# A change to a kernel

A Trainium2 kernel in raw Bass. Each change is traced through the code before it is run; then its result is given, and at the end why.

## The inputs

From the reference program:

~~~python
kernel_name = 'mk_adaln_attn_ffn_d2_seqx_r8_00ec2e'
~~~

The reference program's inputs, by name, type and shape:

~~~text
x: float32 [4, 256, 256]
fside_BxSxS_0: float32 [4, 256, 256]
cond_512: float32 [4, 64]
L0_cond_w: float32 [256]
L0_cond_u: float32 [256]
L0_attn_Wq: float32 [256, 256]
L0_attn_bq: float32 [256]
L0_attn_Wk: float32 [256, 256]
L0_attn_bk: float32 [256]
L0_attn_Wv: float32 [256, 256]
L0_attn_bv: float32 [256]
L0_attn_Wo: float32 [256, 256]
L0_attn_bo: float32 [256]
L0_cond2_w: float32 [256]
L0_cond2_u: float32 [256]
L0_ffn_W1: float32 [1024, 256]
L0_ffn_b1: float32 [1024]
L0_ffn_W2: float32 [256, 1024]
L0_ffn_b2: float32 [256]
L1_cond_w: float32 [256]
L1_cond_u: float32 [256]
L1_attn_Wq: float32 [256, 256]
L1_attn_Wk: float32 [256, 256]
L1_attn_Wv: float32 [256, 256]
L1_attn_Wb: float32 [256, 16]
L1_attn_bb: float32 [16]
L1_attn_Wo: float32 [256, 256]
L1_cond2_w: float32 [256]
L1_cond2_u: float32 [256]
L1_ffn_wg: float32 [256, 8]
L1_ffn_fc1_w: float32 [8, 256, 1024]
L1_ffn_fc1_b: float32 [8, 1024]
L1_ffn_fc2_w: float32 [8, 1024, 256]
L1_ffn_fc2_b: float32 [8, 256]
~~~

## The kernel

This version passes the check below. Parts that the changes do not touch are left out, as marked.

~~~python
from contextlib import ExitStack
import numpy as np
import concourse.bass as bass
from concourse import mybir
F32 = mybir.dt.float32
F32R = mybir.dt.float32r
BF16 = mybir.dt.bfloat16
I32 = mybir.dt.int32
ALU = mybir.AluOpType
ACT = mybir.ActivationFunctionType
AX = mybir.AxisListType
P = 128
B, T, D = 4, 256, 256
N = B * T
CT = D // P
H = 16
HD = D // H
HALF = HD // 2
QT = T // P
VW = HD + 1
NW = 2
NV = 3
GH = 4
NG = H // GH
GHS = (4, 2)
NGS = tuple(H // g for g in GHS)
HID = 1024
MT = HID // P
E = 8
CAP = 2 * N // E
TD = 64
NT = N // P
BLK = 32
NB = P // BLK
NS = T // BLK
HQ = 4
Q4 = H // HQ
QP = Q4 // 2
KG = 5
KP = 4
NK = 3
VB = Q4 * HD + Q4
RUNS_Q = ((0, 1), (0, 2), (1, 3), (0, 1))
RUNS_K = ((0, 2), (0, 2), (0, 1), (2, 3))
SROWS = sum(hi - lo for lo, hi in RUNS_Q) * HD
MROWS = SROWS + 2
MASKED = -1e30
NO_KEY = 1e20
TWO_BF16_ONES = float(np.array([0x3F803F80], np.uint32).view(np.float32)[0])
EXP30 = float(np.exp(np.float32(30.0)))
ROUND = 12582912.0
QMAX = 7.0
THRESHOLD = 0.05
SCORE_SCALE = 1.0 / HD ** 0.5
PRODUCTS = ((0, 0), (0, 1), (1, 0))
RINGS = {
    ("proj", 0): ("big", ("act", "dve")), ("proj", 1): ("mid", ("dve",)), ("vproj", None): ("mid", ("act", "dve")),
    ("scores", 0): ("big", ("dve",)), ("scores", 1): ("mid", ("dve",)),
    ("probs", 0): ("big", ("act",)), ("probs", 1): ("mid", ("act",)),
    ("kscores", None): ("mid", ("act",)), ("kdiag", None): ("mid", ("act",)), ("kprobs", None): ("mid", ("act",)),
    ("pv", 0): ("big", ("act",)), ("pv", 1): ("mid", ("act",)),
    ("otr", 0): ("big", ("dve",)), ("otr", 1): ("mid", ("dve",)),
    ("oT", 0): ("big", ("act",)), ("oT", 1): ("mid", ("act",)),
    ("wo", 0): ("big", ("dve",)), ("wo", 1): ("mid", ("dve",)),
    ("fc1", None): ("big", ("act",)), ("fc2", None): ("big", ("act",)),
    ("ytok", None): ("big", ("act",)), ("xtok", None): ("big", ("dve",)), ("dispT", None): ("small", ("dve",)),
    ("up", None): ("big", ("dve",)), ("down", None): ("small", ("dve",)),
    ("max", None): ("small", ("act",)), ("kmax", None): ("small", ("act",)),
    ("solve", None): ("small", ("dve",)),
    ("route", None): ("small", ("dve",)), ("rank", None): ("small", ("dve",)),
}
BANKS = {"big": ((0, 1, 2), (3, 4, 5)), "mid": ((0, 1), (2, 3)), "small": ((6,), (7,))}
def ring_of(step):
    if (step[0], None) in RINGS:
        return RINGS[step[0], None]
    return RINGS.get((step[0], step[1] if len(step) > 1 else None))
def group_blocks(g):
    return {0: (7,), 1: (0, 6), 2: (1, 5), 3: (2, 4), 4: (3,)}[g]
def later_blocks(g):
    return {0: (0,), 1: (1, 6), 2: (2, 5), 3: (3, 4)}[g]
def spread(chain, ahead):
    o = []
    for i, unit in enumerate(chain):
        o += [unit] + ahead[i * len(ahead) // len(chain):(i + 1) * len(ahead) // len(chain)]
    return o
def first_layer():
    units = [(0, 2), (1, 0), (0, 3), (1, 1), (2, 0), (2, 1), (1, 2), (3, 0), (2, 2), (1, 3), (3, 1), (2, 3), (3, 2), (3, 3)]
    stream = [("wkv", *units[0])]
    for i, unit in enumerate(units):
        stream += [("wkv", *units[i + 1])] if i + 1 < len(units) else []
        stream += [("back", *unit), ("weigh", *unit)]
    stream = iter(stream)
    order, vector = [], []
    def both(*steps):
        order.extend(steps)
        vector.extend(steps)
    def others(*steps):
        order.extend(steps)
    def vec(*steps):
        vector.extend(steps)
    def recur(n=1):
        for _ in range(n):
            step = next(stream)
            both(step)
            if step[0] == "wkv":
                both(("scale", *step[1:]))
    both(("keys", 0), ("values", 0), ("wkv", 0, 0), ("scale", 0, 0), ("keys", 1), ("back", 0, 0), ("weigh", 0, 0), ("gate", 0, 0))
    others(("proj", 0, 0))
    both(("values", 1), ("wkv", 0, 1), ("scale", 0, 1), ("back", 0, 1))
    vec(("proj", 0, 0))
    both(("split", 0, 0), ("weigh", 0, 1), ("gate", 0, 1))
    others(("proj", 0, 1))
    both(("keys", 2), ("keys", 3), ("values", 2))
    recur(1)
    vec(("proj", 0, 1))
    both(("values", 3), ("largest", 0), ("split", 0, 1), ("scores", 0, 0, 0), ("largest", 1), ("scores", 0, 0, 1))
    recur(2)
    both(("scores", 0, 0, 2), ("limit", 0), ("scores", 0, 0, 3), ("minus", 0, 0), ("max", 0, 0))
    recur(1)
    both(("ternary", 0), ("limit", 1))
    recur(1)
    both(("ternary", 1))
    for b in range(B):
        nxt, third, last = b + 1 < B, b + 2 < B, b - 1
        both(("probs", 0, b, 0))
        if nxt:
            both(("scores", 0, b + 1, 0))
        if b:
            both(("oT", 0, last))
        recur()
        both(("probs", 0, b, 1))
        if nxt:
            both(("scores", 0, b + 1, 1))
        if b:
            others(("wo", 0, last))
        recur()
        if b:
            vec(("wo", 0, last))
            both(("gate", 1, last))
        both(("probs", 0, b, 2))
        if nxt:
            both(("scores", 0, b + 1, 2))
        if third:
            both(("gate", 0, b + 2))
        recur()
        both(("probs", 0, b, 3))
        if nxt:
            both(("scores", 0, b + 1, 3), ("minus", 0, b + 1))
        if third:
            others(("proj", 0, b + 2))
        recur()
        if b:
            others(("fc1", last, 0), ("fc1", last, 1))
        if nxt:
            others(("max", 0, b + 1))
        if b == 0:
            both(("alpha", 0), ("alpha", 1))
        recur()
        if third:
            vec(("proj", 0, b + 2))
        both(("pv", 0, b))
        recur()
        if third:
            both(("split", 0, b + 2))
        if b:
            others(("fc2", last))
        others(("otr", 0, b))
        recur()
        if b:
            vec(("fc2", last))
        vec(("otr", 0, b))
        recur()
    last = B - 1
    both(("oT", 0, last))
    recur()
    both(("wo", 0, last), ("gate", 1, last))
    others(("fc1", last, 0), ("fc1", last, 1), ("fc2", last))
    for step in stream:
        both(step)
        if step[0] == "wkv":
            both(("scale", *step[1:]))
    vec(("fc2", last))
    both(("quant",))
    return order, vector
def make_order():
    def groups(kind, layer, b):
        n = {"kscores": KG, "kprobs": KP}.get(kind, NGS[layer])
        return [(kind, layer, b, j) for j in range(n)]
    o = first_layer()[0]
    def keys_then_queries(b):
        return [("proj", 1, b, 1), ("split", 1, b, 1), ("proj", 1, b, 0), ("split", 1, b, 0)]
    o += [("requant", 0), ("gate", 2, 0)] + keys_then_queries(0) + [("qload", 0), ("vproj", 0), ("requant", 1), ("gate", 2, 1)]
    o += keys_then_queries(1) + [("qload", 1), ("vproj", 1), ("requant", 2), ("requant", 3), ("gate", 2, 2)]
    o += groups("kscores", 1, 0) + [("kmax", 1, 0)] + groups("scores", 1, 0)[:4] + [("kdiag", 0), ("den", 0), ("blocks", 0)]
    o += groups("kprobs", 1, 0) + groups("scores", 1, 0)[4:] + [("minus", 1, 0), ("max", 1, 0)]
    o += groups("kscores", 1, 1) + [("kmax", 1, 1)] + keys_then_queries(2)
    o += groups("probs", 1, 0) + [("qload", 2), ("kdiag", 1)] + groups("kprobs", 1, 1) + [("vproj", 2)]
    def one_each(steps):
        return [[step] for step in steps]
    def queries(b):
        return one_each(groups("scores", 1, b)) + [[("minus", 1, b), ("max", 1, b)]]
    def out(b):
        return [[("oT", 1, b)], [("wo", 1, b), ("gate", 3, b)]]
    p1, p2, p3 = (one_each(groups("probs", 1, b)) for b in range(1, B))
    ahead = [queries(1) + one_each(groups("kscores", 1, 2)) + [[("kmax", 1, 2)], [("gate", 2, 3)], [("proj", 1, 3, 1), ("split", 1, 3, 1)],
                                                             [("proj", 1, 3, 0), ("split", 1, 3, 0)], [("vproj", 3)], [("kdiag", 2)]],
             [[("otr", 1, 0)]] + p1[:3] + [[("oT", 1, 0)]] + p1[3:6] + out(0)[1:] + p1[6:] + [[("qload", 3)]]
             + one_each(groups("kscores", 1, 3)) + [[("kmax", 1, 3)]] + queries(2)[:4] + [[("kdiag", 3)]] + queries(2)[4:],
             [[("otr", 1, 1)]] + p2[:3] + [[("oT", 1, 1)]] + p2[3:6] + out(1)[1:] + p2[6:] + queries(3),
             [[("otr", 1, 2)]] + p3[:3] + [[("oT", 1, 2)]] + p3[3:6] + out(2)[1:] + p3[6:]]
    for b in range(B):
        solve = [[("inverse", b)] + ([("den", b + 1), ("blocks", b + 1)] if b + 1 < B else []) + [("solve", b, 0, 0), ("solve", b, 0, 1)]]
# ... lines 213 to 215 left out
        if b + 2 < B:
            o += groups("kprobs", 1, b + 2)[:3]
        o += [("pv", 1, b)]
        if b + 2 < B:
            o += groups("kprobs", 1, b + 2)[3:]
    o += [("otr", 1, B - 1)] + sum(out(B - 1), [])
    o += [("route",)] + [("ytok", i) for i in range(B)] + [("choice", 0), ("rank", 0), ("choice", 1), ("rank", 1)]
    o += [("xtok", i) for i in range(B)]
# ... lines 224 to 231 left out
ORDER = make_order()
def lag(order):
    o, held, solving = [], [], False
    for step in order:
        chain = step[0] in ("inverse", "update", "solve", "den", "blocks")
        if step[0] == "inverse":
            solving = True
        if solving and not chain:
            if step[0:2] == ("gate", 2):
                o.append(step)
                continue
            if step[0] == "minus" or step[0] == "kscores" and step[3] == KG - 1:
                o += held + [step]
                held = []
                continue
            if ring_of(step) and any(ring_of(h) for h in held):
                o += held
                held = []
            held.append(step)
            continue
        o.append(step)
        if step[0] == "solve" and step[2] == NS - 1 or not solving:
            solving = solving and step[-1] == 0
        if step[0] in ("update", "solve") and step[-1] == 1 or not solving:
            o += held
            held = []
    return o + held
DVE_ORDER = lag(first_layer()[1] + ORDER[len(first_layer()[0]):])
assert all([s for s in DVE_ORDER if s[0] == k] == [s for s in ORDER if s[0] == k]
           for k in ("wkv", "weigh", "gate", "minus", "otr", "wo", "proj", "split", "scores"))
def count_rings():
    seen = {r: 0 for r in BANKS}
    freed = {(r, s, e): 0 for r in BANKS for s in range(2) for e in ("act", "dve")}
    last = {}
    out = {}
    for step in ORDER:
        use = ring_of(step)
        if use is None:
            continue
        ring, engines = use
        n = seen[ring]
        slot = n % 2
        before = {}
        for bank in BANKS[ring][slot]:
            before.update(last.get(bank, {}))
        seen[ring] += 1
        after = {}
        for e in engines:
            freed[ring, slot, e] += 1
            after[e] = freed[ring, slot, e]
        for bank in BANKS[ring][slot]:
            last[bank] = {(ring, slot, e): after[e] for e in engines}
        out[step] = (ring, slot, n, before, after)
    return out
USE = count_rings()
NUMBER = {}
for _step in ORDER:
    NUMBER[_step] = sum(1 for s in NUMBER if s[0] == _step[0])
CONSTS = {"ident": P, "tri": P, "ones": P, "cos": T, "sin": CT * T, "masks": 4 * P, "rev": E,
          "trash": 2 * NT}
CONST_W = sum(CONSTS.values())
CONST_AT = {}
# ... lines 294 to 297 left out
COLS = {"w": 4 * CT, "u": 4 * CT, "bq": CT, "bk": CT, "bo": CT, "b1": MT, "b2": CT, "fb1": E * MT}
COL_W = sum(COLS.values())
COL_AT = {}
# ... lines 301 to 304 left out
PARTS_W = 2 * 2 * (CT * HID + MT * D + MT * CAP + CT * CAP)
def program(nc, d):
    with ExitStack() as ctx:
        def sem(name):
            return ctx.enter_context(nc.semaphore(name))
        words = (nc.sbuf_usable_end - nc.sbuf_base) // 4 - 16
        with nc.sbuf_tensor("arena", [P, words], F32) as arena:
            pass
        ctx.enter_context(nc.sbuf_tensor("below_parts", [P, words - PARTS_W], F32))
        psum = ctx.enter_context(nc.psum_tensor("psum", [P, 8, 512], F32))
        top = [0]
        def take(n, at=None):
            if at is None:
                at, top[0] = top[0], top[0] + n
                assert top[0] <= words, (top[0], words)
            return arena[:, at:at + n]
        def v3(ap, a):
            return ap.rearrange("p (a b) -> p a b", a=a)
# ... lines 323 to 329 left out
        QK, KQ, QK_STRICT, KQ_STRICT = range(4)
        tf = take(4 * B)
        dec = take(4 * CT * B)
        back = take(4 * CT * B)
        bvb = take(D)
        bbb = take(Q4)
        small = take(80)
        xT = v3(take(CT * N), CT)
        G = [v3(take(CT * N), CT) for _ in range(2)]
        wq, wk, wo = (v3(take(CT * D), CT) for _ in range(3))
        wvb_flat = take(CT * HQ * VB)
        wv = v3(wvb_flat[:, 0:CT * D], CT)
        wvb = wvb_flat.rearrange("p (c q n) -> p c q n", c=CT, q=HQ)
        wgate = v3(wvb_flat[:, 0:CT * E], CT)
        th = v3(take(CT * T), CT)
        cond = v3(th[:, 0, :], B)
        r1 = top[0]
        stack = {}
        for name in ("q", "k", "kq"):
            for par in (1, 0) if name == "kq" else (0, 1):
                stack[name, par] = take(H * T // 2).bitcast(BF16).rearrange("p (h t) -> p h t", h=H)
        part = take(2 * 3 * CT * T // 2).bitcast(BF16).rearrange("p (o a c) -> p o a c", o=2, a=3)
        qf = v3(take(2 * CT * T), 2)
        vflat = [take(QT * H * VW + 32 - VW) for _ in range(NV)]
        uflat = take(QT * H * VW + 32 - VW)
        vaug = [f[:, 0:QT * H * VW].rearrange("p (t h e) -> p t h e", t=QT, h=H) for f in vflat]
        uaug = uflat[:, 0:QT * H * VW].rearrange("p (t h e) -> p t h e", t=QT, h=H)
        vz = [f[:, 0:NS * Q4 * HD].rearrange("p (s q e) -> p s q e", s=NS, q=Q4) for f in vflat]
        prob = take(H * (T + P)).rearrange("p (h t) -> p h t", h=H)
        otok = v3(take(QT * D), QT)
        oT = v3(take(CT * T), CT)
        mnegs = {k: take(QT * H) for k in ("max", "kmax")}
        mparts = {k: take(QT * H).bitcast(BF16) for k in ("max", "kmax")}
        mT = [take(P // 2).bitcast(BF16) for _ in range(2)]
        rec = take(QT * H)
        r2 = top[0]
        fsT, ek, ekv = (v3(take(CT * N), CT) for _ in range(3))
        scans = [[v3(take(CT * T), CT) for _ in range(4)] for _ in range(2)]
        euks = [v3(take(CT * T), CT) for _ in range(2)]
        w1 = v3(take(CT * HID), CT)
        w2 = v3(take(MT * D), MT)
        e_end = top[0]
        top[0] = r2
        later = [[take(Q4 * (T - (s + 1) * BLK)).rearrange("p (q i) -> p q i", q=Q4) for s in range(NS - 1)]
                 for _ in range(2)]
        ublk = take(NS * Q4 * BLK).rearrange("p (s q e) -> p s q e", s=NS, q=Q4)
        diag = take(BLK * BLK)
        blkA = take(BLK * BLK)
        blkX = take(BLK * BLK)
        blkT = take(BLK * BLK // 4)
        invT = [take(BLK * BLK) for _ in range(2)]
        cT = take(BLK)
        beta = [take(NS * Q4) for _ in range(2)]
# ... lines 383 to 389 left out
        def oraw(layer, b):
            return v3(oraw0 if layer == 0 else invT[b % 2], 4)
        top_all = top[0]
        top[0] = r1
        fcw = [(v3(take(CT * HID), CT), v3(take(MT * D), MT)) for _ in range(NW)]
        b2b = v3(G[0].rearrange("p a b -> p (a b)"), E)
        ytok_flat = take(NT * D)
        ytok = v3(ytok_flat, NT)
        xtok = v3(take(NT * D), NT)
        dtok = [v3(ytok_flat[:, i * 2 * D:(i + 1) * 2 * D], 2) for i in range(2)]
        eo = [v3(ytok_flat[:, i * 2 * D:(i + 1) * 2 * D], 2) for i in range(2, 4)]
        got = [v3(fcw[0][i].rearrange("p a b -> p (a b)"), NT) for i in range(2)]
        outt = v3(fcw[1][0].rearrange("p a b -> p (a b)"), NT)
        rt = take(24 * NT * E)
        idx = take(4 * NT).bitcast(I32)
        assert top[0] <= words - PARTS_W, (top[0], words, PARTS_W, r1)
        top[0] = max(top[0], top_all)
        def parts_of(name, rows, n):
            return [[ctx.enter_context(nc.sbuf_tensor(f"{name}_{which}_parts{i}", [P, rows, n], F32R))
                     for which in ("first", "second")] for i in range(2)]
        w_parts = [parts_of("fc1", CT, HID), parts_of("fc2", MT, D)]
        h_parts = parts_of("hidden", MT, CAP)
        d_parts = parts_of("input", CT, CAP)
        rows_order = [s for s in ORDER if s[0] in ("max", "kmax")]
        tern_flat = take(CT * HID, at=r1 + 4 * (H * T // 2))
        oraw0 = take(QT * H * 32, at=r1 + 5 * (H * T // 2))
        zero = oraw0[:, 0:D]
        hid = v3(tern_flat, MT)
        ffn = [v3(f[:, 0:CT * T], CT) for f in (take(CT * T, at=r1 + 5 * (H * T // 2) + QT * H * 32), vflat[1], vflat[2],
                                                otok.rearrange("p t c -> p (t c)"))]
        def tern_tmp(i):
            return v3(tern_flat, (CT, MT)[i])
        def tern_part(i, k):
            return small[:, 8 + 3 * i + k:9 + 3 * i + k]
        def limit(i, k):
            return small[:, 24 + 2 * i + k:25 + 2 * i + k]
        def x_count(g, b):
            return (g - 1) * B + b + 1
        def stack_of(name, layer, b):
            return b % (NK if layer and name == "k" else 2)
        def stack_count(name, layer, b):
            loads = [(l, i) for l in range(layer + 1) for i in range(B) if (l, i) <= (layer, b) and (l or name != "kq")
                     and stack_of(name, l, i) == stack_of(name, layer, b)]
            return 16 * len(RUNS_Q) * len(loads)
        def row_count(name, layer, b):
            n = b // 2 + 1
            if layer and name == "q":
                n += B // 2
            return 16 * n * (1 if name == "q" else HQ)
        R = {}
        rt_at = [0]
        def ra(n):
            rt_at[0] += n
            return rt[:, rt_at[0] - n:rt_at[0]]
        for k in ("logit", "exp", "score", "score2", "t1"):
            R[k] = ra(NT * E)
        for k in ("oh", "pre"):
            R[k] = [ra(NT * E) for _ in range(2)]
        for k in ("mx", "sum", "rec"):
            R[k] = ra(NT)
        for k in ("m", "key", "gate", "pos", "valid", "slot", "tmp", "base"):
            R[k] = [ra(NT) for _ in range(2)]
        idx_s = [idx[:, s * NT:(s + 1) * NT] for s in range(2)]
        idx_g = [idx[:, (2 + s) * NT:(3 + s) * NT] for s in range(2)]
        def big(slot, bank):
            return psum[:, 3 * slot + bank, :]
        def wide(slot):
            return psum[:, 3 * slot:3 * slot + 2, :]
        def pair(slot):
            return psum[:, 2 * slot:2 * slot + 2, :]
        def two(layer, slot):
            return pair(slot) if layer else wide(slot)
        def one(layer, slot):
            return two(layer, slot)[:, 0, :]
        def heads_of(layer, slot):
            if layer:
                return (pair(slot)[:, 0, :].rearrange("p (h t) -> p h t", h=GHS[1]),
                        pair(slot)[:, 1, 0:GHS[1] * P].rearrange("p (h t) -> p h t", h=GHS[1]))
            return (wide(slot).rearrange("p a (h t) -> p (a h) t", h=2),
                    big(slot, 2).rearrange("p (h t) -> p h t", h=GH))
        def block_cols(slot, most, n):
            at = 0 if n == most else 2 * most
            return pair(slot)[:, :, at:at + 2 * n].rearrange("p a (q n) -> p a q n", q=QP)
        def score_cols(slot, g, s):
            return block_cols(slot, T - g * BLK, (s + 1) * BLK)
        def later_cols(slot, g, s):
            return block_cols(slot, T - (g + 1) * BLK, T - (s + 1) * BLK)
        def acc(half):
            return psum[:, 4 + half, :].rearrange("p (q i) -> p q i", q=QP)
        def single(slot):
            return psum[:, 6 + slot, :]
# ... lines 481 to 508 left out
        tern_abs = sem("ternary_absolute")
        tern_cnt = sem("ternary_counts")
        tern_lim = sem("ternary_limits")
        tern_above = sem("ternary_excess_sums")
# ... lines 513 to 539 left out
        HALVES = [slice(i * H // 2, (i + 1) * H // 2) for i in range(2)]
        def bt(b):
            return slice(b * T, (b + 1) * T)
        def wait_done(eng, step, by):
            ring, slot, n, before, after = USE[step]
            eng.wait_ge(freed[ring, slot, by], after[by])
        def wait_pe(eng, step):
            eng.wait_ge(written[USE[step][0]], USE[step][2] + 1)
        Z_PER_B = 2 * (NS - 1)
        def z_count(b, s, half):
            return Z_PER_B * b + 2 * (s - 1) + half + 1
        def upd_count(b, s, half):
            return Z_PER_B * b + 2 * s + half + 1
        @block.sync
        def _(sp):
# ... lines 555 to 560 left out
            for w_, n_ in ((wq, "wq0"), (wk, "wk0"), (wv, "wv0"), (wo, "wo0")):
                sp.dma_start(w_, d[n_]).then_inc(loaded["att0"], 16)
            sp.dma_start(bvb, d["bv"].rearrange("(o c) -> o c", o=1).to_broadcast([P, D])).then_inc(loaded["att0"], 16)
            for hh in range(HQ):
# ... lines 565 to 571 left out
            def load_expert(e):
                for i in range(2):
                    if e >= NW:
                        sp.wait_ge(w_second[i], e - NW + 1)
                    sp.dma_start(fcw[e % NW][i], d[("fc1", "fc2")[i]][e]).then_inc(w_loaded[e % NW], 16)
            def load_dispatched(e):
                if e >= 2:
                    wait_pe(sp, ("dispT", e - 2))
                sp.dma_start(dtok[e % 2], d["disp"][e * CAP:(e + 1) * CAP, :].rearrange("(s p) c -> p s c", p=P)
                             ).then_inc(dtok_loaded[e % 2], 16)
            def load_stack(name, layer, b, i, runs):
                at = stack_of(name, layer, b)
                rows = d["parts"][layer * B + b, i].rearrange("a c (e h) t -> (a c e) h t", h=H)
                r = 0
                for lo, hi in runs:
                    sp.dma_start(stack[name, at][r:r + (hi - lo) * HD, :, :], rows[lo * HD:hi * HD, :, :]
                                 ).then_inc(stacked[name, at], 16)
                    r += (hi - lo) * HD
            for step in ORDER:
# ... lines 591 to 639 left out
                elif kind == "solve" and step[3] == 1:
# ... lines 641 to 644 left out
                    if b and s == 0:
                        wait_pe(sp, ("pv", 1, b - 1))
                    for hh in range(HQ):
                        sp.dma_start(uaug[r * BLK:(r + 1) * BLK, t, hh * Q4:(hh + 1) * Q4, 0:HD], ublk[hh * BLK:(hh + 1) * BLK, s, :, 0:HD]
                                     ).then_inc(u_moved, 16)
                elif kind == "route":
                    sp.wait_ge(gated, NUMBER["gate", 3, B - 1] + 1)
                    for e in range(NW):
                        load_expert(e)
# ... lines 654 to 676 left out
        def _(pe):
            def acquire(step):
                ring, slot, n, before, after = USE[step]
                for key in before:
                    pe.wait_ge(freed[key], before[key])
                return slot
            def mm(out, lhsT, rhs, start=True, stop=True):
                return nc.tensor.matmul(out, lhsT, rhs, start=start, stop=stop)
            def wrote(step, ins):
                ins.then_inc(written[USE[step][0]], 1)
            count = {}
            for step in ORDER:
# ... lines 689 to 691 left out
                if kind == "proj":
                    layer, b = step[1:3]
                    g = 0 if layer == 0 else 2
                    pe.wait_ge(gated, NUMBER["gate", g, b] + 1)
                    if b == 0:
                        pe.wait_ge(loaded[f"att{layer}"], 16 * (5 if layer == 0 else 3))
# ... lines 698 to 824 left out
                elif kind == "pv":
                    _, layer, b = step
                    wait_done(pe, ("probs", layer, b, NGS[layer] - 1), "act")
                    if layer == 0:
                        wait_done(pe, ("proj", 0, b), "dve")
                        val = vflat[b % NV]
                    else:
# ... lines 832 to 840 left out
                elif kind == "otr":
                    _, layer, b = step
                    wait_done(pe, ("pv", layer, b), "act")
                    slot = acquire(step)
                    raw = oraw(layer, b)
# ... lines 846 to 850 left out
                elif kind == "oT":
                    _, layer, b = step
                    wait_done(pe, ("otr", layer, b), "dve")
                    slot = acquire(step)
                    out = v3(one(layer, slot), CT)
# ... lines 856 to 870 left out
                elif kind == "fc1":
                    _, b, half = step
                    if i == 0:
                        pe.wait_ge(tern_ready, 2)
                    pe.wait_ge(gated, NUMBER["gate", 1, b] + 1)
                    slot = acquire(step)
                    out = wide(slot).rearrange("p a (m t) -> p (a m) t", m=2)
# ... lines 878 to 923 left out
                elif kind == "route":
                    pe.wait_ge(gated, NUMBER["gate", 3, B - 1] + 1)
                    slot = acquire(step)
                    wg = wgate
# ... lines 928 to 990 left out
        def _(act):
            own = [0]
            def step_(ins):
                own[0] += 1
                ins.then_inc(act_own, 1)
            def settle():
                act.wait_ge(act_own, own[0])
            def filled(step):
                wait_pe(act, step)
                return USE[step][1]
            def give_back(step, ins):
                ins.then_inc(freed[USE[step][0], USE[step][1], "act"], 1)
            A = nc.scalar.activation
            act.wait_ge(exps_ready, 1)
            A(tf[:, B:2 * B], tf[:, 0:B], ACT.Exp, scale=-1.0).then_inc(ek_ready, 1)
            act.wait_ge(loaded["columns"], 16)
            A(small[:, 0:4 * CT], col["w"], ACT.Exp).then_inc(ek_ready, 1)
            for step in ORDER:
# ... lines 1009 to 1038 left out
                elif kind == "gate":
# ... lines 1040 to 1045 left out
                    if n:
                        act.wait_ge(gated, n)
                    A(th, xT[:, :, bt(b)], ACT.Tanh, scale=0.5).then_inc(tanh_ready, 1)
                elif kind == "proj" and step[1] == 0:
                    _, layer, b = step
# ... lines 1051 to 1066 left out
                elif kind == "vproj":
                    b = step[1]
                    slot = filled(step)
                    if b < NV:
                        wait_pe(act, ("pv", 0, B - 1))
                    give_back(step, A(vz[b].rearrange("p (a s) q e -> p a s (q e)", a=2),
                                      pair(slot)[:, :, 0:NB * VB].rearrange("p a (s n) -> p a s n", s=NB)[:, :, :, 0:Q4 * HD],
# ... lines 1074 to 1083 left out
                elif kind == "probs":
                    _, layer, b, j = step
                    slot = filled(step)
                    if b or layer:
                        pl, pb = (layer, b - 1) if b else (0, B - 1)
                        wait_pe(act, ("pv", pl, pb))
                    hs = slice(j * GHS[layer], (j + 1) * GHS[layer])
                    scale = 1.0 if layer else SCORE_SCALE
                    hi, lo = heads_of(layer, slot)
                    step_(A(prob[:, hs, 0:T], hi, ACT.Exp, scale=scale))
                    give_back(step, A(prob[:, hs, T:T + P], lo, ACT.Exp, scale=scale))
                elif kind == "kdiag":
                    b = step[1]
# ... lines 1097 to 1099 left out
                    else:
                        act.wait_ge(gate_ready, NUMBER["weigh", 3, B - 1] + 1)
                    give_back(step, A(diag, pair(slot).rearrange("p a n -> p (a n)"), ACT.Exp))
                elif kind == "kprobs":
                    _, layer, b, g = step
                    slot = filled(step)
                    if g == 0 and b >= 2:
                        act.wait_ge(acc_written, upd_count(b - 2, NS - 2, 1))
                    for s in later_blocks(g):
# ... lines 1109 to 1113 left out
                elif kind == "kscores":
# ... lines 1115 to 1117 left out
                    for s in group_blocks(g):
                        cols_ = score_cols(slot, g, s)
                        for q in range(Q4):
                            n = s * Q4 + q
                            s_ = cols_[:, q // QP, q % QP, :]
                            ins = A(s_, s_, ACT.Exp, bias=nbias[:, n:n + 1], accum_out=ncc[b][:, n:n + 1])
                    give_back(step, ins)
                elif kind == "pv":
                    _, layer, b = step
                    slot = filled(step)
                    n = NUMBER[step]
                    if layer == 0:
                        if b:
                            wait_pe(act, ("otr", 0, b - 1))
                        else:
                            act.wait_ge(disp_zero, 16)
                    else:
                        wait_pe(act, ("solve", b, NS - 1, 1))
                        act.wait_ge(invT_ready, b + 1)
                    give_back(step, A(oraw(layer, b), two(layer, slot).rearrange("p a (g t) -> p (a g) t", g=2), ACT.Copy))
                elif kind == "oT":
                    slot = filled(step)
                    n = NUMBER[step]
                    if n:
                        prev = [s for s in ORDER if s[0] == "wo"][n - 1]
                        wait_pe(act, prev)
                    give_back(step, A(oT, v3(one(step[1], slot), CT), ACT.Copy))
                elif kind == "limit":
                    i = step[1]
                    w_ = (w1, w2)[i]
                    act.wait_ge(tern_lim, i + 1)
                    if i:
                        act.wait_ge(tern_abs, i)
                    for k, sign in enumerate((1.0, -1.0)):
                        A(tern_tmp(i), w_, ACT.Relu, bias=limit(i, 1), scale=sign, accum_out=tern_part(i, k)).then_inc(tern_above, 1)
                        act.wait_ge(tern_above, 2 * i + k + 1)
                elif kind == "ternary":
                    i = step[1]
                    act.wait_ge(tern_cnt, i + 1)
                    A(tern_tmp(i), (w1, w2)[i], ACT.Square, accum_out=tern_part(i, 2)).then_inc(tern_abs, 1)
                elif kind == "fc1":
                    _, b, half = step
                    slot = filled(step)
                    if half == 0:
                        if b:
                            wait_pe(act, ("fc2", b - 1))
                        else:
                            act.wait_ge(tern_ready, 2)
                            act.wait_ge(tern_abs, 2)
                    out = wide(slot).rearrange("p a (m t) -> p (a m) t", m=2)
                    for mm_ in range(MT // 2):
                        m = half * (MT // 2) + mm_
                        ins = A(hid[:, m, :], out[:, mm_, :], ACT.Gelu, bias=col["b1"][:, m:m + 1], scale=small[:, 56:57])
                        if mm_ < MT // 2 - 1:
                            step_(ins)
                        else:
                            give_back(step, ins)
                elif kind == "fc2":
                    b = step[1]
                    slot = filled(step)
                    if b:
                        wait_pe(act, ("pv", 0, b) if b < B - 1 else ("oT", 0, b))
                    for c in range(CT):
                        ins = A(ffn[b][:, c, :], big(slot, 0)[:, c * T:(c + 1) * T], ACT.Identity,
                                bias=col["b2"][:, c:c + 1], scale=small[:, 57:58])
                        if c < CT - 1:
                            step_(ins)
# ... lines 1185 to 1189 left out
                elif kind == "ytok":
                    n = step[1]
                    slot = filled(step)
                    give_back(step, A(ytok[:, 2 * n:2 * n + 2, :], v3(big(slot, 0), 2), ACT.Copy))
                elif kind == "up":
                    _, e, half = step
                    slot = filled(step)
                    out = wide(slot).rearrange("p a (m t) -> p (a m) t", m=2)
                    for mm_ in range(MT // 2):
                        m = half * (MT // 2) + mm_
                        ins = A(out[:, mm_, :], out[:, mm_, :], ACT.Gelu,
                                bias=col["fb1"][:, e * MT + m:e * MT + m + 1])
                        if mm_ < MT // 2 - 1:
                            step_(ins)
                        else:
# ... lines 1205 to 1213 left out
        def _(dve):
            V = nc.vector
            own = [0]
            def st(ins):
                own[0] += 1
                ins.then_inc(dve_own, 1)
            def settle():
                dve.wait_ge(dve_own, own[0])
            def link(ins):
                st(ins)
                settle()
            def filled(step):
                wait_pe(dve, step)
                return USE[step][1]
            def give_back(step, ins):
                ins.then_inc(freed[USE[step][0], USE[step][1], "dve"], 1)
            def after_give_back(step):
                wait_done(dve, step, "dve")
            def r3(name, s=None):
                return v3(R[name] if s is None else R[name][s], NT)
            def e8(ap):
                return ap.unsqueeze(2).to_broadcast([P, NT, E])
# ... lines 1236 to 1251 left out
            for step in DVE_ORDER:
# ... lines 1253 to 1284 left out
                elif kind == "weigh":
# ... lines 1286 to 1298 left out
                    if c == 2:
                        wait_pe(dve, ("proj", 0, b))
                    elif c == 3:
                        wait_pe(dve, ("fc1", b, 1))
# ... lines 1303 to 1313 left out
                elif kind == "proj":
                    layer, b = step[1:3]
                    slot = filled(step)
                    if layer == 0:
                        if b == 0:
                            dve.wait_ge(aug_ready, NV + 1)
                        if b >= NV:
                            wait_pe(dve, ("pv", 0, b - NV))
                        give_back(step, V.tensor_tensor(
                            vaug[b % NV][:, :, :, 0:HD], big(slot, 2).rearrange("p (t h e) -> p t h e", t=QT, h=H),
# ... lines 1324 to 1332 left out
                elif kind == "split":
# ... lines 1334 to 1340 left out
                    else:
                        of, o = (1, 0), slice(0, 2)
                        wait_done(dve, ("proj", layer, b), "act")
                    link(V.tensor_tensor(qf[:, o], qf[:, o], part[:, o, 0], ALU.subtract))
                    link(V.tensor_copy(part[:, o, 1], qf[:, o]))
# ... lines 1346 to 1371 left out
                elif kind == "scores":
# ... lines 1373 to 1378 left out
                    give_back(step, V.tensor_reduce(mneg[:, j * n:(j + 1) * n], lo, axis=AX.X, op=ALU.max, negate=True))
                elif kind == "minus":
                    _, layer, b = step
                    n = NUMBER[step]
                    mneg, mpart = mnegs["max"], mparts["max"]
                    after_give_back(("scores", layer, b, NGS[layer] - 1))
                    settle()
                    link(V.tensor_scalar_min(mneg, mneg, NO_KEY))
                    if n:
                        wait_pe(dve, [s for s in ORDER if s[0] == "max"][n - 1])
                    hi, lo = (mpart[:, i * QT * H:(i + 1) * QT * H].rearrange("p (h t) -> p t h", t=QT)
                              for i in range(2))
                    link(V.tensor_copy(hi, v3(mneg, QT)))
                    V.tensor_tensor(lo, v3(mneg, QT), hi, ALU.subtract).then_inc(mparts_ready["max"], 1)
                elif kind == "otr":
                    _, layer, b = step
                    n = NUMBER[step]
                    slot = filled(step)
                    o_ = two(layer, slot).rearrange("p t (h e) -> p t h e", h=H)
                    if n:
                        prev = [s for s in ORDER if s[0] == "oT"][n - 1]
                        wait_pe(dve, prev)
                    r_ = v3(rec, QT)
                    link(V.reciprocal(r_, o_[:, :, :, HD]))
                    give_back(step, V.tensor_tensor(otok.rearrange("p t (h e) -> p t h e", h=H), o_[:, :, :, 0:HD],
                                                    r_.unsqueeze(3).to_broadcast([P, QT, H, HD]), ALU.mult))
                elif kind == "wo":
                    _, layer, b = step
                    slot = filled(step)
# ... lines 1408 to 1416 left out
                            else:
                                give_back(step, ins)
                    else:
                        give_back(step, V.tensor_tensor(y, src, y, ALU.add))
                    after_give_back(step)
                    V.nop().then_inc(x_ready, 1)
                elif kind == "largest":
                    i = step[1]
                    if i == 0:
                        dve.wait_ge(loaded["tern"], 32)
                    V.tensor_reduce(small[:, 32 + i:33 + i], (w1, w2)[i], axis=AX.XY, op=ALU.max,
                                    apply_absolute_value=True).then_inc(tern_in, 1)
                elif kind == "limit":
                    i = step[1]
                    dve.wait_ge(tern_max, i + 1)
                    st(V.tensor_scalar(limit(i, 0), small[:, 34 + i:35 + i], THRESHOLD, None, ALU.mult))
                    V.tensor_scalar(limit(i, 1), small[:, 34 + i:35 + i], -THRESHOLD, None, ALU.mult).then_inc(tern_lim, 1)
                    dve.wait_ge(tern_lim, i + 1)
                elif kind == "ternary":
                    i = step[1]
                    w_ = (w1, w2)[i]
                    tmp = tern_tmp(i)
                    settle()
                    dve.wait_ge(tern_above, 2 * (i + 1))
                    link(V.tensor_scalar(tmp, w_, limit(i, 1), None, ALU.is_lt))
                    V.scalar_tensor_tensor(out=w_, in0=w_, scalar=limit(i, 0), in1=tmp, op0=ALU.is_gt, op1=ALU.subtract
                                           ).then_inc(tern_cnt, 1)
                elif kind == "alpha":
                    i = step[1]
                    s_ = small
                    dve.wait_ge(tern_sum, i + 1)
                    sums = s_[:, 16 + 3 * i:19 + 3 * i]
                    st(V.tensor_scalar_max(s_[:, 48:49], sums[:, 2:3], 1.0))
                    link(V.tensor_tensor(s_[:, 50:51], sums[:, 0:1], sums[:, 1:2], ALU.add))
                    st(V.reciprocal(s_[:, 49:50], s_[:, 48:49]))
                    link(V.scalar_tensor_tensor(out=s_[:, 51:52], in0=sums[:, 2:3], scalar=limit(i, 0), in1=s_[:, 50:51],
                                                op0=ALU.mult, op1=ALU.add))
                    V.tensor_tensor(s_[:, 56 + i:57 + i], s_[:, 51:52], s_[:, 49:50], ALU.mult).then_inc(tern_ready, 1)
                    dve.wait_ge(tern_ready, i + 1)
                elif kind == "fc2":
                    b = step[1]
                    wait_done(dve, step, "act")
                    st(V.tensor_reduce(small[:, 60 + b:61 + b], ffn[b], axis=AX.XY, op=ALU.max, apply_absolute_value=True))
                elif kind == "quant":
                    settle()
                    V.tensor_reduce(small[:, 64:65], small[:, 60:64], axis=AX.X, op=ALU.max).then_inc(amax_in, 1)
                    dve.wait_ge(amax_out, 1)
                    link(V.tensor_scalar(small[:, 66:67], small[:, 65:66], 1.0 / QMAX, 1e-8, ALU.mult, ALU.add))
                    link(V.reciprocal(small[:, 67:68], small[:, 66:67]))
# ... lines 1466 to 1505 left out
                elif kind == "inverse":
                    b = step[1]
                    dve.wait_ge(inv_ready, b + 1)
                    if b >= 2:
                        wait_pe(dve, ("otr", 1, b - 2))
                    V.transpose(invT[b % 2].rearrange("p (n i) -> p i n", i=BLK),
                                blkX.rearrange("p (i j) -> p i j", i=BLK)).then_inc(invT_ready, 1)
# ... lines 1513 to 1585 left out
                            link(V.tensor_tensor(R["gate"][i], R["m"][i], R["tmp"][1], ALU.mult))
                            st(V.tensor_tensor(R["gate"][i], R["gate"][i], R["valid"][i], ALU.mult))
# ... lines 1588 to 1592 left out
                        link(V.tensor_tensor(gap, R["gate"][1], R["gate"][0], ALU.subtract))
# ... lines 1594 to 1596 left out
                        st(V.tensor_tensor(R["gate"][0], R["gate"][0], gap, ALU.add))
                        link(V.tensor_tensor(R["gate"][1], R["gate"][1], gap, ALU.subtract))
# ... lines 1599 to 1640 left out
                    ins = V.scalar_tensor_tensor(out=outt[:, t, :], in0=got[i][:, t, :], scalar=R["gate"][i][:, t:t + 1],
                                                 in1=outt[:, t, :] if i else xtok[:, t, :], op0=ALU.mult, op1=ALU.add)
# ... lines 1643 to 1647 left out
        def _(pool):
            own = [0]
            def link(ins):
                own[0] += 1
                ins.then_inc(pool_own, 1)
                pool.wait_ge(pool_own, own[0])
            RED = bass.bass_isa.ReduceOp
            G_ = nc.gpsimd
            def ones_rows(par):
                two = stack["k", par][SROWS:MROWS, :, :].rearrange("p h t -> p (h t)").bitcast(F32)
                G_.memset(two, TWO_BF16_ONES).then_inc(ones_ready, 1)
                pool.wait_ge(ones_ready, par + 1)
# ... lines 1660 to 1665 left out
            for step in ORDER:
# ... lines 1667 to 1673 left out
                elif kind == "ternary":
                    i = step[1]
                    pool.wait_ge(tern_above, 2 * (i + 1))
                    pool.wait_ge(tern_abs, i + 1)
                    G_.partition_all_reduce(small[:, 16 + 3 * i:19 + 3 * i], small[:, 8 + 3 * i:11 + 3 * i], P, RED.add
                                            ).then_inc(tern_sum, 1)
# ... lines 1680 to 1684 left out
                elif kind == "qload" and step[1] == 0:
                    pool.wait_ge(parts_ready[0], B + 1)
                    wait_done(pool, ("fc2", B - 1), "act")
                    pool.wait_ge(gate_ready, NUMBER["weigh", 3, B - 1] + 1)
                    ones_rows(2)
                    G_.memset(ublk, 0.0).then_inc(pad_ready, 1)
                elif kind == "wo" and step[1] == 0 and step[2] == B - 1:
                    wait_pe(pool, step)
                    for w_, n_ in ((wq, "wq1"), (wk, "wk1"), (wo, "wo1")):
                        G_.dma_start(w_, d[n_]).then_inc(loaded["att1"], 16)
                elif kind == "route":
                    wait_pe(pool, ("vproj", B - 1))
# ... lines 1697 to 1747 left out
def _tables():
# ... lines 1749 to 1760 left out
    out["rev"] = np.tile(E - np.arange(E), (P, 1))
    out["trash"] = E * CAP + np.arange(2 * NT)[None, :] * P + p[:, None]
    return np.concatenate([np.asarray(out[k], np.float32) for k in CONSTS], axis=1)
def _rows(a):
    return np.ascontiguousarray(a.reshape(-1, P, a.shape[-1]).transpose(1, 0, 2))
def _col(a):
    return a.reshape(-1, P).T
def kernel(**inputs):
# ... lines 1769 to 1789 left out
    for name, arr in arrays.items():
        arrays[name] = np.ascontiguousarray(arr)
        d[name] = nc.dram_tensor(name, arr.shape, mybir.dt.from_np(arr.dtype), kind="ExternalInput").ap()
    d["parts"] = nc.dram_tensor("parts", (2 * B, 2, 3, CT, P, T), BF16, kind="Internal").ap()
    d["disp"] = nc.dram_tensor("dispatched", (E * CAP + 2 * N, D), F32, kind="Internal").ap()
    d["eo"] = nc.dram_tensor("expert_rows", (E * CAP, D), F32, kind="Internal").ap()
    d["out"] = nc.dram_tensor("out", (N, D), F32, kind="ExternalOutput").ap()
# ... lines 1797 to 1800 left out
~~~

## The check

Each version is built for the chip and then run in the instruction-level simulator with its race detector on. The run must end, and the outputs must be finite and agree with the reference within bounds. A version can fail by a data race, a semaphore race, a deadlock, NaN or inf, wrong values, a read of memory that it has not written, or a refusal by the build. The simulator fills memory that was never written with NaN and refuses most reads of bytes that still belong to an earlier tile.

## Change 1, to the kernel above

~~~diff
--- before.py
+++ after.py
@@ -105,23 +105,24 @@
             if step[0] == "wkv":
                 both(("scale", *step[1:]))
     both(("keys", 0), ("values", 0), ("wkv", 0, 0), ("scale", 0, 0), ("keys", 1), ("back", 0, 0), ("weigh", 0, 0), ("gate", 0, 0))
+    both(("values", 1), ("wkv", 0, 1), ("scale", 0, 1), ("back", 0, 1))
     others(("proj", 0, 0))
-    both(("values", 1), ("wkv", 0, 1), ("scale", 0, 1), ("back", 0, 1))
     vec(("proj", 0, 0))
-    both(("split", 0, 0), ("weigh", 0, 1), ("gate", 0, 1))
+    both(("largest", 0), ("split", 0, 0), ("weigh", 0, 1), ("gate", 0, 1), ("keys", 2), ("keys", 3), ("values", 2))
+    recur(1)
     others(("proj", 0, 1))
-    both(("keys", 2), ("keys", 3), ("values", 2))
+    both(("values", 3), ("largest", 1))
+    vec(("proj", 0, 1))
+    both(("scores", 0, 0, 0), ("limit", 0), ("limit", 1))
     recur(1)
-    vec(("proj", 0, 1))
-    both(("values", 3), ("largest", 0), ("split", 0, 1), ("scores", 0, 0, 0), ("largest", 1), ("scores", 0, 0, 1))
-    recur(2)
-    both(("scores", 0, 0, 2), ("limit", 0), ("scores", 0, 0, 3), ("minus", 0, 0), ("max", 0, 0))
+    both(("scores", 0, 0, 1), ("split", 0, 1), ("scores", 0, 0, 2))
     recur(1)
-    both(("ternary", 0), ("limit", 1))
+    both(("scores", 0, 0, 3), ("minus", 0, 0), ("max", 0, 0), ("ternary", 0))
     recur(1)
-    both(("ternary", 1))
     for b in range(B):
         nxt, third, last = b + 1 < B, b + 2 < B, b - 1
+        if third:
+            both(("gate", 0, b + 2))
         both(("probs", 0, b, 0))
         if nxt:
             both(("scores", 0, b + 1, 0))
@@ -131,37 +132,37 @@
         both(("probs", 0, b, 1))
         if nxt:
             both(("scores", 0, b + 1, 1))
+        if third:
+            others(("proj", 0, b + 2))
         if b:
             others(("wo", 0, last))
         recur()
+        if third:
+            vec(("proj", 0, b + 2))
         if b:
             vec(("wo", 0, last))
             both(("gate", 1, last))
+        else:
+            both(("ternary", 1))
         both(("probs", 0, b, 2))
         if nxt:
             both(("scores", 0, b + 1, 2))
-        if third:
-            both(("gate", 0, b + 2))
         recur()
         both(("probs", 0, b, 3))
         if nxt:
             both(("scores", 0, b + 1, 3), ("minus", 0, b + 1))
-        if third:
-            others(("proj", 0, b + 2))
-        recur()
         if b:
             others(("fc1", last, 0), ("fc1", last, 1))
         if nxt:
             others(("max", 0, b + 1))
+        if third:
+            both(("split", 0, b + 2))
+        recur()
+        recur()
+        both(("pv", 0, b))
         if b == 0:
             both(("alpha", 0), ("alpha", 1))
         recur()
-        if third:
-            vec(("proj", 0, b + 2))
-        both(("pv", 0, b))
-        recur()
-        if third:
-            both(("split", 0, b + 2))
         if b:
             others(("fc2", last))
         others(("otr", 0, b))
@@ -169,10 +170,11 @@
         if b:
             vec(("fc2", last))
         vec(("otr", 0, b))
-        recur()
+        if b < B - 1:
+            recur()
     last = B - 1
     both(("oT", 0, last))
-    recur()
+    recur(2)
     both(("wo", 0, last), ("gate", 1, last))
     others(("fc1", last, 0), ("fc1", last, 1), ("fc2", last))
     for step in stream:
@@ -258,7 +260,9 @@
     return o + held
 DVE_ORDER = lag(first_layer()[1] + ORDER[len(first_layer()[0]):])
 assert all([s for s in DVE_ORDER if s[0] == k] == [s for s in ORDER if s[0] == k]
-           for k in ("wkv", "weigh", "gate", "minus", "otr", "wo", "proj", "split", "scores"))
+           for k in ("wkv", "weigh", "gate", "minus", "split"))
+assert [s for s in DVE_ORDER if ring_of(s) and ring_of(s)[0] == "big" and "dve" in ring_of(s)[1]] == \
+    [s for s in ORDER if ring_of(s) and ring_of(s)[0] == "big" and "dve" in ring_of(s)[1]]
 def count_rings():
     seen = {r: 0 for r in BANKS}
     freed = {(r, s, e): 0 for r in BANKS for s in range(2) for e in ("act", "dve")}
@@ -355,7 +359,8 @@
         vaug = [f[:, 0:QT * H * VW].rearrange("p (t h e) -> p t h e", t=QT, h=H) for f in vflat]
         uaug = uflat[:, 0:QT * H * VW].rearrange("p (t h e) -> p t h e", t=QT, h=H)
         vz = [f[:, 0:NS * Q4 * HD].rearrange("p (s q e) -> p s q e", s=NS, q=Q4) for f in vflat]
-        prob = take(H * (T + P)).rearrange("p (h t) -> p h t", h=H)
+        prob_flat = take(H * (T + P))
+        prob = prob_flat.rearrange("p (h t) -> p h t", h=H)
         otok = v3(take(QT * D), QT)
         oT = v3(take(CT * T), CT)
         mnegs = {k: take(QT * H) for k in ("max", "kmax")}
@@ -419,6 +424,8 @@
                                                 otok.rearrange("p t c -> p (t c)"))]
         def tern_tmp(i):
             return v3(tern_flat, (CT, MT)[i])
+        def tern_junk(i):
+            return v3(prob_flat[:, i * CT * HID:(i + 1) * CT * HID], (CT, MT)[i])
         def tern_part(i, k):
             return small[:, 8 + 3 * i + k:9 + 3 * i + k]
         def limit(i, k):
@@ -1146,10 +1153,8 @@
                     i = step[1]
                     w_ = (w1, w2)[i]
                     act.wait_ge(tern_lim, i + 1)
-                    if i:
-                        act.wait_ge(tern_abs, i)
                     for k, sign in enumerate((1.0, -1.0)):
-                        A(tern_tmp(i), w_, ACT.Relu, bias=limit(i, 1), scale=sign, accum_out=tern_part(i, k)).then_inc(tern_above, 1)
+                        A(tern_junk(i), w_, ACT.Relu, bias=limit(i, 1), scale=sign, accum_out=tern_part(i, k)).then_inc(tern_above, 1)
                         act.wait_ge(tern_above, 2 * i + k + 1)
                 elif kind == "ternary":
                     i = step[1]
@@ -1438,6 +1443,8 @@
                     tmp = tern_tmp(i)
                     settle()
                     dve.wait_ge(tern_above, 2 * (i + 1))
+                    if i:
+                        dve.wait_ge(tern_abs, i)
                     link(V.tensor_scalar(tmp, w_, limit(i, 1), None, ALU.is_lt))
                     V.scalar_tensor_tensor(out=w_, in0=w_, scalar=limit(i, 0), in1=tmp, op0=ALU.is_gt, op1=ALU.subtract
                                            ).then_inc(tern_cnt, 1)
~~~

### Trace

1. The hunks, in order.
 - `first_layer` prologue: moves `proj`, `largest`, `limit`, `split(0,1)`, `scores(0,0,*)`, `ternary`. Touches `big` ring steps, `tern_*` semaphores, `qf`/`part`.
 - Batch loop: `gate(0,b+2)` goes to the front, `proj(0,b+2)` to after `scores(b+1,1)`, `split(0,b+2)` to after `max`. `ternary(1)` goes into trip 0 and `alpha` to after `pv`. The `recur` calls change.
 - Tail: the last trip's `recur` is dropped and `recur(2)` follows.
 - Asserts: fewer kinds are compared, and a new comparison covers the `big` ring's DVE users.
 - `prob_flat` is named and `tern_junk(i)` is added over it.
 - ACT `limit`: its output goes to `tern_junk(i)` and the wait on `tern_abs` is removed.
 - DVE `ternary`: gains `wait_ge(tern_abs, i)` for i=1.

2. Can `next(stream)` run out? The stream has 1 + 13 + 28 = 42 steps. The new prologue takes 4. Trips 0 to 2 take 8 each (oT, wo, probs2, two after `split`, after `alpha`, after `otr`, end), which is 24; trip 3 takes 7, and then `recur(2)` runs. The total is 37, and the final `for step in stream` takes the other 5. It does not run out.

3. Does each gate find its weigh before it? By stream index: weigh(0,2)=3, weigh(1,0)=6, weigh(0,3)=9, weigh(1,1)=12, weigh(1,2)=21, weigh(1,3)=30.
 - gate(0,2) opens trip 0 with 4 steps taken (0..3), so index 3 is just in.
 - gate(0,3) opens trip 1 with 12 taken, above 9.
 - gate(1,0) comes at 14 taken, gate(1,1) at 22, gate(1,2) at 30, gate(1,3) at 37. All are sufficient.
 Gate(0,3) now precedes gate(1,0), but the printed waits take their counts from `NUMBER`, rebuilt from `ORDER`, and both engines see gates in one order by the assert.

4. Does a weigh wait on a PE step that stands behind it? `if c == 2: wait_pe(dve, ("proj", 0, b))`: weigh(2,2)=27 falls in trip 2 and proj(0,2) is in trip 0; weigh(2,3)=36 is in the tail and proj(0,3) is in trip 1. `c == 3` waits for fc1(b,1): weigh(3,0)=24 is in trip 2, fc1(0,1) in trip 1. weigh(3,1)=33 is in trip 3, fc1(1,1) in trip 2. weigh(3,2)=39 and weigh(3,3)=41 come after the tail's fc1. No cycle.

5. The `big` ring's DVE order. Start: proj00, proj01, scores 0..3 in both lists. Trip 1 `ORDER`: scores(2,0), scores(2,1), proj03, wo00, scores(2,2), scores(2,3), otr. The vector list takes `vec(proj)` then `vec(wo)` after the `recur`, before scores(2,2): the same order. The first uses are proj00 slot 0, proj01 slot 1, scores000 slot 0 and scores001 slot 1; DVE reads proj01 before scores000, so PE gets slot 1 back for scores001. The new assert holds for this part. Layer 1's `scores`, `otr`, `wo` are in `mid`, and `lag` runs on an unchanged rule there, so dropping those kinds from the assert alters nothing executed.

6. `vaug` reuse: proj(0,3) comes earlier in trip 1. DVE has `if b >= NV: wait_pe(dve, ("pv", 0, b - NV))`, that is pv(0,0), which is issued in trip 0. Closed.

7. `qf`, `part` and the stacks. proj(0,2) on ACT rewrites `qf`, and split(0,1) stands before the loop in both lists. proj(0,3) is in trip 1 and split(0,2) in trip 0. split(0,b+2) follows probs(0,b,3) in `ORDER`, so a load into stack slot b%2 that waits for those probs still waits on an earlier step. scores(0,2,0) in trip 1 comes after split(0,2). The SP lines and ACT proj lines are partly left out. What is printed shows producers before consumers.

8. Could `limit` deadlock ahead of `ternary(0)`? ACT in order: limit0 waits `tern_lim` 1; limit1 waits `tern_lim` 2. The old wait `tern_abs >= 1` would be met only by ACT's own later ternary0, but it is removed. DVE limit0 and limit1 wait `tern_max` 1 and 2; largest0 and largest1 precede them in both lists. DVE largest0 waits `loaded["tern"]` 32; where those loads are issued is left out.

9. `tern_above` now climbs to 4 before ternary0. DVE `wait_ge(tern_above, 2 * (i + 1))` needs 2, then 4; all increments come from ACT in order, each waited by ACT, so 2 still means both relus of w1 are complete. The write to `w1` by DVE is ordered after its readers.

10. What replaces the removed wait for `tern_tmp`? `tern_flat` is shared by i=0 and i=1. Order: DVE writes tmp0, STT reads it (`tern_cnt` 1), ACT Square overwrites it (`tern_abs` 1), DVE ternary1 waits `tern_abs` 1, writes tmp1, then `tern_cnt` 2, Square again. Every pair is ordered by a completion semaphore.

11. Who else owns `prob_flat`? Its size is 16*384 = 6144 words; the junk spans 0:2048 and 2048:4096. Views are [P,2,1024] and [P,8,256], matching w1 and w2. The two relus of one i overwrite each other, but `act.wait_ge(tern_above, 2 * i + k + 1)` separates them. The first real use is probs(0,0,0), an ACT write later in `ORDER`, after the wait for 4. The pv matmul reads it only after those writes. The `fcw`/`ytok` aliases from r1 are of the last phase and end below `prob_flat`. The Trainium skill's ScalarE page allows bias, scale and accumulator output into SBUF, so the operand is legal.

12. Small cells: relu1 writes small 11 and 12, and the Pool reduction for i=0 reads 8:11. The bytes are disjoint. The reduction for i=1 waits `tern_above` 4 and `tern_abs` 2.

13. `ternary(1)` and `alpha` in trip 0: DVE ternary1, ACT Square, Pool sum, DVE alpha after pv. PE's first fc1 is in trip 1 and waits `tern_ready` 2; ACT's fc1 waits that and `tern_abs` 2 before it writes `hid` over `tern_flat`. Between them no printed layer-0 step uses `kq` space. Closed.

14. PE and ACT in trip 1: fc1(0,*) needs gate(1,0) and `big` slots, which DVE freed at scores(2,2) and scores(2,3); max(0,2) needs `minus`, which is before it in `ORDER`. DVE's split(0,3) waits only for proj(0,3) as far as printed. No loop of waits.

15. Weighing: the riskiest new access is the ACT junk write into `prob_flat`, closed by the in-order waits on `tern_above` before probs. The next is tmp1 over Square0, closed by `dve.wait_ge(tern_abs, i)`. The remaining doubt is in left-out SP, Pool and ACT lines. The forecast is that the version passes.

Verdict before the run: it passes the check (chance of passing: 82 in 100).

### Result

The version passed the check. It also gave the right result on a Trainium2 chip.

## Why change 1 passed

A near version deadlocked:

~~~text
DeadlockException: Deadlock detected!
simulate(): machine quiescent with 11 timeline(s) still parked — deadlock:
  Core 0: ACT waits for an instruction of its own.
  Core 0: ACT is stuck at I-6950 (Activation, kernel.py:1156): ternary_absolute (Sem163) is 0 and must be >= 1. ACT I-6965 (Activation, kernel.py:1161) would add 1, but comes 10 instructions after this wait, on the same engine; 1 more instruction would add to it.
  Core 0: DVE is stuck at I-8025 (TensorScalarPtr, kernel.py:1315): tanh_ready (Sem140) is 2 and must be >= 3. ACT I-6967 (Activation, kernel.py:1052) would add 1, but comes 11 instructions after I-6950, where ACT is stuck; 13 more instructions would add to it.
[cut]
~~~

From that version to this one:

~~~diff
--- before.py
+++ after.py
@@ -360,5 +360,6 @@
         uaug = uflat[:, 0:QT * H * VW].rearrange("p (t h e) -> p t h e", t=QT, h=H)
         vz = [f[:, 0:NS * Q4 * HD].rearrange("p (s q e) -> p s q e", s=NS, q=Q4) for f in vflat]
-        prob = take(H * (T + P)).rearrange("p (h t) -> p h t", h=H)
+        prob_flat = take(H * (T + P))
+        prob = prob_flat.rearrange("p (h t) -> p h t", h=H)
         otok = v3(take(QT * D), QT)
         oT = v3(take(CT * T), CT)
@@ -424,4 +425,6 @@
         def tern_tmp(i):
             return v3(tern_flat, (CT, MT)[i])
+        def tern_junk(i):
+            return v3(prob_flat[:, i * CT * HID:(i + 1) * CT * HID], (CT, MT)[i])
         def tern_part(i, k):
             return small[:, 8 + 3 * i + k:9 + 3 * i + k]
@@ -1151,8 +1154,6 @@
                     w_ = (w1, w2)[i]
                     act.wait_ge(tern_lim, i + 1)
-                    if i:
-                        act.wait_ge(tern_abs, i)
                     for k, sign in enumerate((1.0, -1.0)):
-                        A(tern_tmp(i), w_, ACT.Relu, bias=limit(i, 1), scale=sign, accum_out=tern_part(i, k)).then_inc(tern_above, 1)
+                        A(tern_junk(i), w_, ACT.Relu, bias=limit(i, 1), scale=sign, accum_out=tern_part(i, k)).then_inc(tern_above, 1)
                         act.wait_ge(tern_above, 2 * i + k + 1)
                 elif kind == "ternary":
@@ -1443,4 +1444,6 @@
                     settle()
                     dve.wait_ge(tern_above, 2 * (i + 1))
+                    if i:
+                        dve.wait_ge(tern_abs, i)
                     link(V.tensor_scalar(tmp, w_, limit(i, 1), None, ALU.is_lt))
                     V.scalar_tensor_tensor(out=w_, in0=w_, scalar=limit(i, 0), in1=tmp, op0=ALU.is_gt, op1=ALU.subtract
~~~

The place most open to breakage is ACT's `limit(1)`. In the first kernel the order has `("ternary", 0), ("limit", 1)`, so ACT's Square, which increments `tern_abs`, was issued before `act.wait_ge(tern_abs, i)`. The change issues `("limit", 0), ("limit", 1)` well before `("ternary", 0)`. With the old wait, ACT waits on its own later Square.

The near version shows this. ACT is stuck at I-6950 with `ternary_absolute` at 0 against 1, and the producer I-6965 comes later on the same engine. DVE waits for `tanh_ready` 3, the third gate's Tanh, which ACT I-6967 would supply behind the stuck wait.

The passing version removes that wait. It can do so because the Relus now write `tern_junk(i)` in `prob_flat`, not `tern_tmp(i)`, which DVE and Square use for matrix 0. The remaining overlap, DVE writing matrix 1's `tmp` over Square 0's output, is ordered by `dve.wait_ge(tern_abs, i)`. ACT waits for every Relu before the later `probs` write `prob`.

The rule comes from the code and the message: an engine's in-order stream cannot pass a wait whose only increments come later in that stream. Removing the wait while keeping the shared buffer is not run.

The trace in hindsight. The forecast was right. Step 8 decided it: the old wait "would be met only by ACT's own later ternary0", which is the near version's deadlock. Steps 10 and 11 close the buffers. The stream counts recount correctly: 42 steps, 37 taken, 5 left.

Step 14 is false where it says `fc1(0,*)` needs slots "which DVE freed at scores(2,2) and scores(2,3)". The `big` ring runs probs(1,3), scores(2,3), fc1(0,0), fc1(0,1), so fc1(0,0) follows probs(1,3), freed by ACT; only fc1(0,1) follows scores(2,3). No cycle arises either way.

Step 13 is false where it says that "no printed layer-0 step uses `kq` space" between them. `oraw0` is taken at `r1 + 5 * (H * T // 2)`, the start of `stack["kq", 0]`, and ACT's `pv` for (0,0) writes it in trip 0. `tern_flat` covers only `stack["kq", 1]`, so the two do not overlap and the step's conclusion stands.

Steps 7, 8, 14 and 15 lean partly on left-out load, store or wait lines. The pass settles these doubts for the simulator, and the chip gave the right result.

To carry over. When a step is moved earlier in one engine's stream, check that each semaphore it waits on is not incremented only by a later step of that same engine. If the wait is dropped, find the buffer it protected and the line that now orders its users.
